# A change to a kernel

A Trainium2 kernel in Tile for eight cores. Each change is traced through the code before it is run; then its result is given, and at the end why.

## The inputs

From the reference program:

~~~python
kernel_name = 'mk_adj_resnorm_d2_adj_r2_a3da42'
~~~

The reference program's inputs, by name, type and shape, before any split over the cores:

~~~text
x: bfloat16 [4096, 64]
adj: bfloat16 [4096, 4096]
L0_gnn_W_gat: bfloat16 [64, 64]
L0_gnn_a_gat: bfloat16 [128, 1]
L0_gnn_w_ih_e: bfloat16 [192, 128]
L0_gnn_w_hh_e: bfloat16 [192, 64]
L0_gnn_b_ih_e: bfloat16 [192]
L0_gnn_b_hh_e: bfloat16 [192]
L0_gnn_w_ih_n: bfloat16 [192, 64]
L0_gnn_w_hh_n: bfloat16 [192, 64]
L0_gnn_b_ih_n: bfloat16 [192]
L0_gnn_b_hh_n: bfloat16 [192]
L1_gnn_t: bfloat16 [1]
~~~

## The kernel

This version passes the check below.

~~~python
import contextlib
import concourse.bass as bass
from concourse import mybir
from concourse.masks import make_identity
BF = mybir.dt.bfloat16
F32 = mybir.dt.float32
ALU = mybir.AluOpType
ACT = mybir.ActivationFunctionType
NEG = 9000000000000000.0
EPS = 1e-5
NT = 4
GROUPS = [list(range(8))]
EIGHTS = [(0, 8), (8, 16), (16, 24), (24, 32)]
HALVES = [(0, 16), (16, 32)]
LOADS = {0: EIGHTS, 1: EIGHTS, 2: HALVES, 3: HALVES}
PIECES = [LOADS, LOADS, {t: EIGHTS for t in range(NT)}]
ORDER = """
mn0.0@DVE rl0.0@DVE mp0.0@DVE M3.0.0@PE M2.0.0@PE T.w@PE mn1.0@DVE M3.1.0@PE M0.0.0@PE wh1@ACT mp1.0@DVE M1.1.0@PE
wh0@DVE T.wg@PE M0.1.0@PE rl1.0@DVE M1.0.0@PE wh2@ACT wgT@DVE M2.1.0@PE pu@PE mn0.8@DVE M3.0.8@PE uu@ACT mp0.8@DVE
T.x@PE M1.0.8@PE xT@ACT M0.0.8@PE mark0.8@POOL mark1.0@POOL mark0.0@POOL M3.1.8@PE mn1.8@DVE mark1.8@POOL rl1.8@ACT
pgx.2@PE mp1.8@DVE pgx.1@PE pgx.0@PE M0.1.8@PE rl0.8@ACT M2.1.8@PE M1.1.8@PE mark0.16@POOL rl0.16@DVE M3.0.16@PE
dh@POOL cf0@DVE T.i@PE cf1@POOL mp0.16@DVE M2.0.8@PE cf3@POOL winT@ACT cf2@DVE M2.0.16@PE df@POOL ndh@DVE xd.3@DVE
nf1@POOL M0.0.16@PE xx.3@DVE rl1.16@ACT M3.1.16@PE mn1.16@DVE pc@PE mn0.16@DVE M1.1.16@PE mark1.16@POOL mp1.16@DVE
nf0@POOL D1.1@PE D3.1@PE D0.1@PE wc@ACT D2.1@PE M1.0.16@PE M0.1.16@PE M2.1.16@PE mn0.24@DVE rl0.24@ACT M3.0.24@PE
mark0.24@POOL nf3@POOL mp0.24@DVE D0.0@PE D2.0@PE D1.0@PE M1.0.24@PE D3.0@PE M0.0.24@PE mn1.24@DVE rl1.24@ACT
M2.0.24@PE mp1.24@DVE mark1.24@POOL T.e@PE nf2@POOL M3.1.24@PE s_b.0@DVE M0.1.24@PE f1.0@DVE wieT@ACT ng.0@DVE T1.0@PE
f0.0@DVE M2.1.24@PE sT.0@ACT M1.1.24@PE fl2.0@DVE fk.0@DVE gs.0@PE mx.0@DVE s_b.1@ACT mark2.0@POOL M3.2.0@PE mp2.0@DVE
rl2.0@ACT D3.2@PE T1.1@PE D1.2@PE D2.2@PE D0.2@PE M3.2.8@PE mn2.0@DVE M0.2.8@PE sT.1@ACT M0.2.0@PE ex.0@ACT f1.1@DVE
M2.2.0@PE rl2.8@ACT f0.1@DVE exd.0@POOL M1.2.0@PE den.0@DVE ng.1@DVE fl2.1@DVE ri.0@DVE gs.1@PE M1.2.8@PE fk.1@DVE
ww.0@POOL mx.1@DVE M3.2.24@PE mp2.16@DVE mark2.16@POOL ex.1@ACT M3.2.16@PE g1.0@ACT M2.2.8@PE exd.1@POOL rl2.16@ACT
den.1@DVE gb.0@DVE M0.2.24@PE ri.1@DVE rl2.24@DVE T2.0@PE ww.1@POOL T3.0@PE M0.2.16@PE mn2.16@DVE gT.0@ACT M2.2.24@PE
gb.1@ACT M2.2.16@PE g1.1@ACT mark3.0@POOL mp3.0@DVE rl3.0@ACT gg.0@PE M1.2.16@PE M1.2.24@PE mn3.0@DVE T2.1@PE
M0.3.0@PE th.0@ACT D0.3@PE M0.3.8@PE f1.2@DVE rl3.8@ACT D1.3@PE M1.3.8@PE f0.2@DVE zz.0@POOL t1.0@DVE T3.1@PE
M2.3.0@PE fl2.2@DVE ng.2@DVE np.0@DVE D2.3@PE M1.3.0@PE mark3.16@POOL mp3.16@DVE fk.2@POOL gT.1@ACT pgx.3@PE
enter@POOL nn.0@ACT gg.1@PE s_b.2@ACT M2.3.8@PE mx.2@DVE mn3.16@DVE th.1@ACT M0.3.16@PE ex.2@ACT T1.2@PE M0.3.24@PE
zz.1@ACT t1.1@DVE exd.2@POOL sT.2@ACT M1.3.24@PE den.2@DVE dn.0@POOL np.1@DVE M1.3.16@PE ri.2@DVE rl3.16@DVE nn.1@ACT
M3.3.0@PE ww.2@POOL s_b.3@ACT rl3.24@DVE D3.3@PE zd.0@POOL M3.3.8@PE g1.2@ACT T1.3@PE f1.3@DVE gb.2@ACT M2.3.16@PE
f0.3@DVE s1.0@POOL sT.3@ACT T2.2@PE ng.3@DVE T3.2@PE gs.2@PE fl2.3@DVE gs.3@PE dn.1@POOL gT.2@ACT fk.3@DVE M3.3.24@PE
s2.0@DVE mx.3@DVE the.3@ACT gg.2@PE y1.0@DVE ex.3@ACT M3.3.16@PE zd.1@POOL t1e.3@DVE th.2@ACT M2.3.24@PE den.3@DVE
npe.3@DVE y.0@POOL zze.3@ACT ri.3@DVE exd.3@DVE nne.3@ACT s1.1@POOL t1.2@DVE zz.2@ACT ww.3@DVE np.2@DVE dne.3@POOL
gb.3@ACT g1.3@DVE nn.2@ACT s2.1@POOL st.0@DVE T2.3@PE zde.3@POOL T3.3@PE mv.0@DVE dn.2@DVE y1.1@ACT qv.0@DVE gT.3@ACT
s1e.3@POOL zd.2@DVE y.1@DVE rs.0@POOL gg.3@PE s1.2@DVE xe.3@ACT st.1@DVE thn.3@ACT s2.2@DVE thz.3@ACT b0.3@POOL
mv.1@DVE y1.2@ACT t1n.3@DVE qv.1@POOL zx.3@DVE omd.3@ACT nb.0@POOL npn.3@DVE y.2@DVE rs.1@POOL nnn.3@ACT base.3@DVE
st.2@DVE out.0@ACT mm.3@DVE mv.2@DVE nb.1@POOL y.3@DVE qv.2@DVE send0@POOL st.3@DVE out.1@ACT rs.2@POOL mv.3@DVE
qv.3@DVE send1@POOL rs.3@POOL out.2@DVE send2@POOL out.3@DVE send3@POOL
"""
def input_shard_spec():
    return {"adj": (("core_a", "core_b", "hbm"), None)}
class Op:
    def __init__(self, name, engs, deps, fn, take=None, give=None, bank=None):
        self.name, self.engs, self.deps, self.fn, self.take, self.give, self.bank = name, engs, deps, fn, take, give, bank
class Graph:
    def __init__(self):
        self.ops = {}
    def add(self, name, engs, deps, fn, **kw):
        assert name not in self.ops, name
        self.ops[name] = op = Op(name, engs, [d for d in deps if d is not None], fn, **kw)
        return op
def kernel(tc, ins, outs):
    nc = tc.nc
    adj, x = ins["adj"], ins["x"]
    out = outs[0]
    E = mybir.EngineType
    with contextlib.ExitStack() as stack:
        cp = stack.enter_context(tc.sbuf_pool(name="const", bufs=1))
        bp = stack.enter_context(tc.psum_pool(name="bank", bufs=1))
        tp = stack.enter_context(tc.psum_pool(name="tr", bufs=2))
        stack.enter_context(tc.manual_schedule(engines={E.PE, E.DVE, E.Activation, E.SP, E.Pool}))
        def sb(name, shape, dt=F32):
            return cp.tile(shape, dt, name=name)
        aT = [sb(f"aT{t}", [128, 32, 128], BF) for t in range(NT)]
        xq = sb("xq", [128, 32, 66], BF)
        x_v = x[:, :].rearrange("(k p) f -> p k f", p=128)
        wieT = sb("wieT", [128, 192], BF)
        nhalf = sb("nhalf", [128, 1])
        warm = sb("warm", [128, 128], BF)
        tl = sb("tl", [128, 1])
        wh = sb("wh", [128, 512], BF)
        xT = sb("xT", [128, 4, 128], BF)
        xo = sb("xo", [128, 4, 128], BF)
        wgT = sb("wgT", [128, 128], BF)
        wg = sb("wg", [128, 128], BF)
        av = sb("av", [128, 2], BF)
        wnat = sb("wnat", [128, 3, 2, 128], BF)
        wien = sb("wien", [128, 2, 128], BF)
        wc = sb("wc", [128, 192], BF)
        gab = sb("gab", [128, NT, 2, 128], BF)
        nc.vector.memset(warm[:], 0.0)
        nc.vector.memset(nhalf[:], -0.5)
        nc.vector.memset(wnat[:, 0:2], 0.0)
        nc.vector.memset(wnat[:, 2], 0.0)
        nc.vector.memset(wg[:], 0.0)
        nc.vector.memset(av[:], 0.0)
        nc.vector.memset(wien[:], 0.0)
        nc.vector.memset(xo[:], 0.0)
        nc.vector.memset(xo[:, :, 64:66], 1.0)
        nc.vector.memset(wh[:], 0.0)
        nc.vector.memset(xq[:, :, 64:65], 1.0)
        nc.vector.memset(gab[:], 0.0)
        def load_x(queue, k0, k1):
            queue.dma_start(out=xq[:, k0:k1, 0:64], in_=x_v[:, k0:k1, :])
        def load_a(t, k0, k1):
            nc.sync.dma_start_transpose(out=aT[t][:, k0:k1, :],
                                        in_=adj[128 * t:128 * (t + 1), 128 * k0:128 * k1])
        load_x(nc.scalar, 0, 8)
        nc.scalar.activation(tl[:], nhalf[:], ACT.Tanh)
        nc.scalar.dma_start(out=wg[0:64, 0:64], in_=ins["L0_gnn_W_gat"][:, :])
        nc.scalar.dma_start(out=av[0:64, :], in_=ins["L0_gnn_a_gat"][:, :].rearrange("(c p) o -> p (c o)", p=64))
        db = sb("db", [128, 4], BF)
        pid = nc.scalar.partition_id()
        nc.scalar.dma_start(out=xo[:, :, 0:64],
                            in_=x[bass.ds(pid * 512, 512), :].rearrange("(t p) f -> p t f", t=4))
        for piece in EIGHTS:
            load_a(0, *piece)
            load_a(1, *piece)
            if piece[1] < 32:
                load_x(nc.sync, piece[1], piece[1] + 8)
        nc.sync.dma_start(out=wien[0:96], in_=ins["L0_gnn_w_ih_e"][:, :].rearrange("(c p) f -> p c f", p=96))
        for t in (2, 3):
            for piece in HALVES:
                load_a(t, *piece)
        def load_w(n):
            nc.gpsimd.dma_start(out=wnat[0:96, n, :, 0:64],
                                in_=ins["L0_gnn_" + ("w_hh_e", "w_hh_n", "w_ih_n")[n]][:, :]
                                .rearrange("(c p) f -> p c f", p=96))
        load_w(0)
        load_w(1)
        idb = sb("idb", [128, 128], BF)
        make_identity(nc, idb[:])
        bias = {k: ins["L0_gnn_" + k][:].rearrange("(o f) -> o f", o=1)
                for k in ("b_ih_e", "b_hh_e", "b_ih_n", "b_hh_n")}
        nc.gpsimd.dma_start(out=wh[64:65, 0:192], in_=bias["b_ih_e"])
        nc.gpsimd.dma_start(out=wh[64:65, 192:384], in_=bias["b_ih_n"])
        nc.gpsimd.dma_start(out=wh[65:66, 0:128], in_=bias["b_hh_e"][:, 0:128])
        nc.gpsimd.dma_start(out=wh[65:66, 192:320], in_=bias["b_hh_n"][:, 0:128])
        nc.gpsimd.dma_start(out=wh[65:66, 384:448], in_=bias["b_hh_e"][:, 128:192])
        nc.gpsimd.dma_start(out=wh[65:66, 448:512], in_=bias["b_hh_n"][:, 128:192])
        pid = nc.gpsimd.partition_id()
        nc.gpsimd.dma_start(out=db[:], in_=adj[:, :].flatten()[bass.ds(pid * 512, 512, 4097)]
                            .rearrange("(t p) -> p t", p=128))
        load_w(2)
        B = [bp.tile([128, 512], F32, name=f"B{i}") for i in range(6)]
        for i in range(31):
            nc.tensor.matmul(B[5][:, 0:128], warm[:], warm[:], start=(i == 0), stop=(i == 30),
                             skip_group_check=True)
        g = Graph()
        add = g.add
        V, S, P, G = "DVE", "ACT", "PE", "POOL"
        def dv(n, mode=1, ptr=0):
            return (66 + n / mode) / 960 + 0.061 * ptr
        def ac(n, psum=True, ptr=0):
            return (n + (60 if psum else 112)) / 1200 + 0.093 * ptr
        def pe(n):
            return n / 1950 + 0.001
        def copy(eng, dst, src):
            nc.scalar.copy(dst, src) if eng == S else nc.vector.tensor_copy(dst, src)
        def copier(n):
            return {V: dv(n), S: ac(n)}
        ve = {V: nc.vector, G: nc.gpsimd}
        df, dh = sb("df", [128, 4]), sb("dh", [128, 4])
        cf = sb("cf", [128, 4, 4], BF)
        nf = [sb(f"nf{t}", [128, 4, 128], BF) for t in range(NT)]
        small = {V: 0.071, G: 0.185}
        for f, arg in enumerate(((0.0, -1.0, ALU.is_gt, ALU.mult), (0.0, -1.0, ALU.is_lt, ALU.mult),
                                 (-1.0, 0.0, ALU.mult, ALU.min), (-1.0, None, ALU.mult))):
            add(f"cf{f}", small, ["land db"], lambda e, f=f, arg=arg: ve[e].tensor_scalar(cf[:, f, :], db[:], *arg))
        for t in range(NT):
            add(f"nf{t}", {G: 1.0}, [f"cf{f}" for f in range(4)], lambda e, t=t: nc.gpsimd.tensor_tensor(
                nf[t][:], idb[:].unsqueeze(1).to_broadcast([128, 4, 128]),
                cf[:, :, t].unsqueeze(2).to_broadcast([128, 4, 128]), ALU.mult))
        add("df", small, ["land db"], lambda e: ve[e].tensor_copy(df[:], db[:]))
        ndh = sb("ndh", [128, 4])
        add("ndh", small, ["land db"], lambda e: ve[e].tensor_scalar(ndh[:], db[:], -0.5, None, ALU.mult))
        add("dh", small, ["land db"], lambda e: ve[e].tensor_scalar(dh[:], db[:], 0.5, None, ALU.mult))
        winT = sb("winT", [128, 192], BF)
        uu = sb("uu", [128, 195])
        pt = {}
        def tr(key, shape, dt=BF):
            pt[key] = tp.tile(shape, dt, name="tr")
            return pt[key]
        def f_w(e):
            pw = tr("w", [128, 2, 2, 128])
            for n in range(2):
                for c in range(2):
                    nc.tensor.transpose(pw[:, n, c, :], wnat[:, n, c, :], idb[:])
        add("T.w", {P: pe(512)}, ["land wnat.0"], f_w, take="tr")
        whv = wh[0:64, 0:384].rearrange("p (n f) -> p n f", n=2)
        whn = wh[0:64, 384:512].rearrange("p (n f) -> p n f", n=2)
        add("wh0", copier(192), ["T.w"], lambda e: copy(e, whv[:, :, 0:96], pt["w"][0:64, :, 0, 0:96]), bank=6)
        add("wh1", copier(64), ["T.w"], lambda e: copy(e, whv[:, :, 96:128], pt["w"][0:64, :, 1, 0:32]), bank=6)
        add("wh2", copier(128), ["T.w", "wh0", "wh1"], lambda e: copy(e, whn, pt["w"][0:64, :, 1, 32:96]), bank=6,
            give="tr")
        def f_i(e):
            pi = tr("i", [128, 2, 128])
            for c in range(2):
                nc.tensor.transpose(pi[:, c, :], wnat[:, 2, c, :], idb[:])
        add("T.i", {P: pe(256)}, ["land wnat.2"], f_i, take="tr")
        add("winT", copier(192), ["T.i"], lambda e: copy(
            e, winT[:].rearrange("p (c f) -> p c f", c=2), pt["i"][:, :, 0:96]), give="tr")
        def f_x(e):
            px = tr("x", [128, 4, 128])
            for s in range(4):
                nc.tensor.transpose(px[:, s, :], xo[:, s, :], idb[:])
        add("T.x", {P: pe(512)}, ["land xo"], f_x, take="tr")
        add("xT", copier(512), ["T.x"], lambda e: copy(e, xT[:], pt["x"][:]), give="tr")
        add("T.wg", {P: pe(128)}, ["land wg"], lambda e: nc.tensor.transpose(
            tr("wg", [128, 128])[:], wg[:], idb[:]), take="tr")
        add("wgT", copier(128), ["T.wg"], lambda e: copy(e, wgT[:], pt["wg"][:]), give="tr")
        def f_e(e):
            pwe = tr("e", [128, 2, 128])
            for c in range(2):
                nc.tensor.transpose(pwe[:, c, :], wien[:, c, :], idb[:])
        add("T.e", {P: pe(256)}, ["land wien"], f_e, take="tr")
        add("wieT", copier(192), ["T.e"], lambda e: copy(
            e, wieT[:].rearrange("p (c f) -> p c f", c=2), pt["e"][:, :, 0:96]), give="tr")
        add("pc", {P: pe(192)}, ["wgT", "winT"], lambda e: nc.tensor.matmul(
            tr("c", [128, 192], F32)[:], wgT[:], winT[:], start=True, stop=True), take="tr")
        add("wc", copier(192), ["pc"], lambda e: copy(e, wc[:], pt["c"][:]), give="tr")
        def f_u(e):
            pu = tr("u", [128, 195], F32)
            for s in range(3):
                nc.tensor.matmul(pu[:, 65 * s:65 * (s + 1)], av[:, s % 2:s % 2 + 1].to_broadcast([128, 128]), wgT[:, 0:65],
                                 start=True, stop=True, skip_group_check=True)
        add("pu", {P: pe(195)}, ["wgT", "land av"], f_u, take="tr")
        add("uu", {S: ac(195)}, ["pu"], lambda e: nc.scalar.mul(uu[:], pt["u"][:], -1.0), give="tr")
        LO = (0, 65, 130, 194)
        WD = (65, 65, 64, 64)
        bank = {0: (0, 0, 0, 0), 1: (1, 1, 1, 1), 2: (2, 2, 2, 2), 3: (0, 0, 1, 4)}
        pgb = {0: 3, 1: 4, 2: 5, 3: 3}
        FREE = {b: [] for b in range(6)}
        def acc(t, f):
            return B[bank[t][f]][:, LO[f]:LO[f] + WD[f]]
        def masks(t):
            for f, nm in enumerate(("mp", "mn", "rl")):
                dst = sb(f"{nm}{t}", [128, 32, 128], BF)
                fn[f, t] = dst
                for k0, k1 in PIECES[f][t]:
                    n = (k1 - k0) * 128
                    src_land = [f"land aT{t}.{a}" for a, b in LOADS[t] if a < k1 and b > k0]
                    def go(e, f=f, t=t, dst=dst, k0=k0, k1=k1):
                        src = aT[t][:, k0:k1, :]
                        if f == 0:
                            nc.vector.tensor_scalar(dst[:, k0:k1, :], src, 0.0, None, ALU.is_gt)
                        elif f == 1:
                            nc.vector.tensor_scalar(dst[:, k0:k1, :], src, 0.0, None, ALU.is_lt)
                        elif e == S:
                            nc.scalar.activation(dst[:, k0:k1, :], src, ACT.Relu)
                        else:
                            ve[e].tensor_scalar(dst[:, k0:k1, :], src, 0.0, None, ALU.max)
                    add(f"{nm}{t}.{k0}", {V: dv(n, 4)} if f < 2 else {V: dv(n, 4), S: ac(n, False), G: n / 353}, src_land, go)
        fn = {}
        main = {}
        def products(t):
            opened = {}
            for h in range(0, 32, 8):
                for f in (3, 0, 1, 2) if t < NT - 1 else (0, 1, 2, 3):
                    b = bank[t][f]
                    opens = b not in opened
                    if f == 3:
                        dep = [f"land aT{t}.{a}" for a, e in LOADS[t] if a < h + 8 and e > h]
                    else:
                        dep = [f"{('mp', 'mn', 'rl')[f]}{t}.{a}" for a, e in PIECES[f][t] if a < h + 8 and e > h]
                    def go(e, t=t, f=f, h=h, opens=opens):
                        for k in range(h, h + 8):
                            lhsT = aT[t][:, k, :] if f == 3 else fn[f, t][:, k, :]
                            nc.tensor.matmul(acc(t, f), lhsT, xq[:, k, 0:WD[f]], start=opens and k == h,
                                             stop=False, skip_group_check=True)
                    name = f"M{f}.{t}.{h}"
                    add(name, {P: 0.2645},
                        dep + [f"land xq.{h}"] + (FREE[b] if opens else [opened[b]]), go, bank=b)
                    opened.setdefault(b, name)
                    main.setdefault((t, f), []).append(name)
            for f in range(4):
                def go(e, t=t, f=f):
                    nc.tensor.matmul(acc(t, f), nf[t][:, f, :], xo[:, t, 0:WD[f]], start=False, stop=False,
                                     skip_group_check=True)
                add(f"D{f}.{t}", {P: pe(WD[f])}, ["land xo", f"nf{t}", opened[bank[t][f]]], go, bank=bank[t][f])
                main[t, f].append(f"D{f}.{t}")
        mine = sb("mine", [128, 4, 64], BF)
        every = sb("every", [32, 4, 8, 256], BF)
        def tail(t):
            last = t == NT - 1
            def W(name, shape, dt=F32):
                return sb(f"{name}{t}", shape, dt)
            pg = B[pgb[t]]
            pn = B[bank[t][0]][:, 0:130].rearrange("p (c f) -> p c f", c=2)
            accP = B[bank[t][0]][:, 0:130]
            cnt = pn[:, :, 64]
            x_t = xo[:, t, 0:64]
            def op(name, engs, deps, fnc, **kw):
                add(f"{name}.{t}", engs, [d if isinstance(d, str) and (" " in d or d in g.ops) else f"{d}.{t}"
                                          for d in deps], fnc, **kw)
            def bop(b, *args):
                op(*args, bank=b)
            PN = main[t, 0] + main[t, 1]
            if bank[t][0] == bank[t][2]:
                PN = PN + main[t, 2] + main[t, 3]
            bop(pgb[t], "pgx", {P: pe(512)}, ["xT", "land wh", "wh0", "wh1", "wh2"] + FREE[pgb[t]], lambda e: nc.tensor.matmul(
                pg[:], xT[:, t, :], wh[:], start=True, stop=False, skip_group_check=True))
            s_b, sT = W("s_b", [128, 2, 64], BF), W("sT", [128, 128], BF)
            bop(bank[t][0], "s_b", copier(128), PN, lambda e: copy(e, s_b[:], pn[:, :, 0:64]))
            op("T1", {P: pe(128)}, ["s_b"], lambda e: nc.tensor.transpose(
                tr(("s", t), [128, 128])[:], s_b[:].rearrange("p c f -> p (c f)"), idb[:]), take="tr")
            op("sT", copier(128), ["T1"], lambda e: copy(e, sT[:], pt["s", t][:]), give="tr")
            bop(pgb[t], "gs", {P: pe(192)}, ["sT", "pgx", "wieT"], lambda e: nc.tensor.matmul(
                pg[:, 0:192], sT[:], wieT[:], start=False, stop=False, skip_group_check=True))
            fe = W("fe", [128, 2])
            jk = [W(f"jk{c}_", [128, 130]) for c in range(2)]
            for c in range(2):
                bop(bank[t][0], f"f{c}", {V: dv(130)}, PN + ["uu"], lambda e, c=c: nc.vector.scalar_tensor_tensor(
                    jk[c][:], accP, 1.0, uu[:, 65 * c:65 * c + 130], ALU.mult, ALU.mult, accum_out=fe[:, c:c + 1]))
            ng, fl2, fk, mx = W("ng", [128, 2]), W("fl2", [128, 2]), W("fk", [128, 2]), W("mx", [128, 1])
            bop(bank[t][0], "ng", {V: dv(2)}, PN, lambda e: nc.vector.tensor_scalar(ng[:], cnt, 0.0, NEG, ALU.is_le, ALU.mult))
            op("fl2", {V: dv(2)}, ["f0", "f1"], lambda e: nc.vector.scalar_tensor_tensor(
                fl2[:], fe[:], 0.2, fe[:], ALU.mult, ALU.min))
            op("fk", {V: dv(2), G: 0.142}, ["fl2", "ng"], lambda e: ve[e].tensor_tensor(fk[:], fl2[:], ng[:], ALU.add))
            op("mx", {V: dv(2)}, ["fk"], lambda e: nc.vector.scalar_tensor_tensor(
                mx[:], fk[:, 0:1], NEG, fk[:, 1:2], ALU.min, ALU.min))
            ex = W("ex", [128, 3])
            op("ex", {S: ac(2, False, 1)}, ["mx"], lambda e: nc.scalar.activation(
                ex[:, 1:3], fk[:], ACT.Exp, bias=mx[:], scale=-1.0))
            den, jk2, ri, ww = W("den", [128, 1]), W("jk2", [128, 2]), W("ri", [128, 1]), W("ww", [128, 3])
            bop(bank[t][0], "den", {V: dv(2)}, ["ex"], lambda e: nc.vector.scalar_tensor_tensor(
                jk2[:], cnt, 1.0, ex[:, 1:3], ALU.max, ALU.mult, accum_out=den[:]))
            op("exd", {V: 0.07, G: 0.142}, ["ex"], lambda e: ve[e].tensor_tensor(
                ex[:, 0:1], ex[:, 1:2], ex[:, 2:3], ALU.subtract))
            op("ri", {V: dv(6)}, ["den"], lambda e: nc.vector.reciprocal(ri[:], den[:]))
            op("ww", {V: 0.131, G: 0.262}, ["ri", "exd"], lambda e: ve[e].tensor_scalar(
                ww[:], ex[:], ri[:], None, ALU.mult))
            gT = W("gT", [128, 128], BF)
            def scaled(name, c, f, deps):
                def go(e, dst=gab[:, t, c, 0:64]):
                    if e == S:
                        nc.scalar.activation(dst, acc(t, f), ACT.Copy, scale=ww[:, 2 * c:2 * c + 1])
                    else:
                        nc.vector.tensor_scalar(dst, acc(t, f), ww[:, 2 * c:2 * c + 1], None, ALU.mult)
                bop(bank[t][f], name, {S: ac(64, True, 1), V: dv(64, 1, 1)}, ["ww"] + deps, go)
            RA = main[t, 2] + main[t, 3]
            scaled("g1", 0, 2, RA if bank[t][2] == bank[t][3] else main[t, 2])
            scaled("gb", 1, 3, RA if bank[t][2] == bank[t][3] else main[t, 3])
            def f_t2(e, c):
                if c == 0:
                    tr(("g", t), [128, 128], F32)
                nc.tensor.matmul(pt["g", t][:], gab[:, t, c, :], idb[:], start=(c == 0), stop=(c == 1),
                                 skip_group_check=True)
            op("T2", {P: pe(128)}, ["g1"], lambda e: f_t2(e, 0), take="tr")
            op("T3", {P: pe(128)}, ["gb", "T2"], lambda e: f_t2(e, 1))
            op("gT", copier(128), ["T3"], lambda e: copy(e, gT[:], pt["g", t][:]), give="tr")
            th, t1, npre, nn = (W(n, [128, 2, s]) for n, s in (("th", 128), ("t1", 64), ("npre", 64), ("nn", 64)))
            pg2 = pg[:, 0:384].rearrange("p (a f) -> p a f", a=2)
            pgh = pg[:, 384:512].rearrange("p (a f) -> p a f", a=2)
            dn, zd, s1 = (W(n, [128, 2, 64]) for n in ("dn", "zd", "s1"))
            y = W("y", [128, 64])
            def gru(a, b, sfx, deps):
                s, n = slice(a, b), b - a
                if sfx == "n":
                    for c, nm in ((0, "thn"), (64, "thz")):
                        bop(pgb[t], nm, {S: ac(64)}, deps, lambda e, c=c: nc.scalar.activation(
                            th[:, s, c:c + 64], pg2[:, s, c:c + 64], ACT.Tanh, scale=0.5))
                else:
                    bop(pgb[t], "th" + sfx, {S: ac(128 * n)}, deps, lambda e: nc.scalar.activation(
                        th[:, s, :], pg2[:, s, 0:128], ACT.Tanh, scale=0.5))
                bop(pgb[t], "t1" + sfx, {V: dv(64 * n)}, ["th" + sfx], lambda e: nc.vector.scalar_tensor_tensor(
                    t1[:, s, :], th[:, s, 0:64], 1.0, pgh[:, s, :], ALU.add, ALU.mult))
                bop(pgb[t], "np" + sfx, {V: dv(64 * n)}, ["t1" + sfx], lambda e: nc.vector.scalar_tensor_tensor(
                    npre[:, s, :], t1[:, s, :], 0.5, pg2[:, s, 128:192], ALU.mult, ALU.add))
                op("nn" + sfx, {S: ac(64 * n, False)}, ["np" + sfx], lambda e: nc.scalar.activation(
                    nn[:, s, :], npre[:, s, :], ACT.Tanh))
            zz = W("zz", [128, 2, 64])
            def blend(a, b, sfx):
                s, n = slice(a, b), b - a
                def f_zz(e):
                    if e == S:
                        nc.scalar.activation(zz[:, s, :], th[:, s, 64:128], ACT.Copy, bias=0.5, scale=0.5)
                    else:
                        ve[e].tensor_scalar(zz[:, s, :], th[:, s, 64:128], 0.5, 0.5, ALU.mult, ALU.add)
                op("zz" + sfx, {G: 0.124 + 0.067 * n, S: ac(64 * n, False), V: dv(64 * n, 2)}, ["th" + sfx], f_zz)
                tt = {V: dv(64 * n), G: 0.14 + 0.135 * n}
                op("dn" + sfx, tt, ["nn" + sfx, "land xo"], lambda e: ve[e].tensor_tensor(
                    dn[:, s, :], x_t.unsqueeze(1).to_broadcast([128, n, 64]), nn[:, s, :], ALU.subtract))
                op("zd" + sfx, tt, ["dn" + sfx, "zz" + sfx], lambda e: ve[e].tensor_tensor(
                    zd[:, s, :], zz[:, s, :], dn[:, s, :], ALU.mult))
                op("s1" + sfx, tt, ["zd" + sfx], lambda e: ve[e].tensor_tensor(
                    s1[:, s, :], zd[:, s, :], nn[:, s, :], ALU.add))
            gg = lambda e: nc.tensor.matmul(pg[:, 192:384], gT[:], wc[:], start=False, stop=True,
                                            skip_group_check=True)
            if not last:
                bop(pgb[t], "gg", {P: pe(192)}, ["gT", "gs", "wc"], gg)
                gru(0, 2, "", ["gg"])
                blend(0, 2, "")
                s2 = W("s2", [128, 64])
                op("s2", {V: dv(64), G: 0.275}, ["s1"], lambda e: ve[e].tensor_tensor(
                    s2[:], s1[:, 0, :], s1[:, 1, :], ALU.add))
                y1 = W("y1", [128, 64])
                def f_y1(e):
                    if e == S:
                        nc.scalar.activation(y1[:], s2[:], ACT.Copy, scale=df[:, t:t + 1])
                    else:
                        ve[e].tensor_scalar(y1[:], s2[:], df[:, t:t + 1], None, ALU.mult)
                op("y1", {V: dv(64, 2, 1), G: 0.414, S: ac(64, False, 1)}, ["s2", "df"], f_y1)
                op("y", {V: dv(64), G: 0.275}, ["y1", "land xo"], lambda e: ve[e].tensor_tensor(
                    y[:], y1[:], x_t, ALU.add))
            else:
                gru(0, 1, "e", ["gs"])
                blend(0, 1, "e")
                xe, xd, xx, omd, zx, b0, base, mm = (
                    W(n, [128, 64]) for n in ("xe", "xd", "xx", "omd", "zx", "b0", "base", "mm"))
                tt = {V: dv(64), G: 0.275}
                def both(name, dst, a, b, alu, deps):
                    op(name, tt, deps, lambda e: ve[e].tensor_tensor(dst[:], a, b, alu))
                def scaled_by(name, dst, src, by, deps):
                    def go(e):
                        if e == S:
                            nc.scalar.activation(dst[:], src, ACT.Copy, scale=by)
                        else:
                            ve[e].tensor_scalar(dst[:], src, by, None, ALU.mult)
                    op(name, {V: dv(64, 2, 1), G: 0.414, S: ac(64, False, 1)}, deps, go)
                scaled_by("xd", xd, x_t, dh[:, t:t + 1], ["dh", "land xo"])
                both("xx", xx, xd[:], x_t, ALU.add, ["xd"])
                scaled_by("xe", xe, s1[:, 0, :], df[:, t:t + 1], ["s1e", "df"])
                both("b0", b0, xe[:], xx[:], ALU.add, ["xe", "xx"])
                bop(pgb[t], "gg", {P: pe(192)}, ["gT", "gs", "npe", "wc"], gg)
                gru(1, 2, "n", ["gg"])
                def f_omd(e):
                    if e == S:
                        nc.scalar.activation(omd[:], th[:, 1, 64:128], ACT.Identity, bias=ndh[:, t:t + 1],
                                             scale=dh[:, t:t + 1])
                    else:
                        nc.vector.tensor_scalar(omd[:], th[:, 1, 64:128], 1.0, dh[:, t:t + 1], ALU.subtract, ALU.mult)
                op("omd", {V: dv(64, 1, 1), S: 0.333}, ["thz", "dh", "ndh"], f_omd)
                both("zx", zx, th[:, 1, 64:128], xd[:], ALU.mult, ["thz", "xd"])
                both("base", base, zx[:], b0[:], ALU.add, ["zx", "b0"])
                op("mm", {V: dv(64)}, ["nnn", "omd"], lambda e: nc.vector.tensor_tensor(
                    mm[:], omd[:], nn[:, 1, :], ALU.mult))
                op("y", {V: dv(64)}, ["mm", "base"], lambda e: nc.vector.tensor_tensor(
                    y[:], base[:], mm[:], ALU.subtract))
            st, mv, qv, rs = W("st", [128, 6]), W("mv", [128, 2]), W("qv", [128, 1]), W("rs", [128, 1])
            op("st", {V: dv(64)}, ["y"], lambda e: nc.vector.bn_stats(st[:], y[:]))
            op("mv", {V: dv(8)}, ["st"], lambda e: nc.vector.bn_aggr(mv[:], st[:]))
            op("qv", {V: 0.07, G: 0.151}, ["mv"], lambda e: ve[e].tensor_scalar(
                qv[:], mv[:, 1:2], (0.81 + EPS) / 0.81, EPS * EPS / 0.81, ALU.mult, ALU.add))
            op("rs", {G: 0.505}, ["qv"], lambda e: hold.update(rs=nc.gpsimd.tensor_tensor(rs[:], qv[:], nhalf[:], ALU.pow).ins.name))
            if t < 2:
                nb = W("nb", [128, 1])
                op("nb", {V: 0.131, G: 0.233}, ["rs"], lambda e: ve[e].tensor_scalar(
                    nb[:], mv[:, 0:1], rs[:], -1.0, ALU.mult, ALU.mult))
                op("out", {S: 0.333}, ["nb"], lambda e: nc.scalar.activation(
                    mine[:, t, :], y[:], ACT.Identity, bias=nb[:], scale=rs[:]))
            else:
                op("out", {V: 0.223, G: 0.55}, ["rs"], lambda e: ve[e].tensor_scalar(
                    mine[:, t, :], y[:], mv[:, 0:1], rs[:], ALU.subtract, ALU.mult))
        hold = {}
        for t in range(NT):
            masks(t)
            products(t)
            tail(t)
            FREE[bank[t][0]] = [f"{n}.{t}" for n in ("s_b", "f0", "f1", "ng", "den", "g1", "gb")]
            FREE[pgb[t]] = [f"{n}.{t}" for n in (("npe", "npn") if t == NT - 1 else ("np", "th", "t1"))]
        marks = []
        for t in range(NT):
            for k0, k1 in LOADS[t]:
                def go(e, n=len(marks), src=aT[t][0:32, k1 - 1, 127:128]):
                    nc.gpsimd.tensor_copy(every[:, 0, 0, n:n + 1], src)
                add(f"mark{t}.{k0}", {G: 0.124}, [f"land aT{t}.{k0}"], go)
                marks.append(f"mark{t}.{k0}")
        def enter(e):
            hold["cc"] = stack.enter_context(
                tc.collective(replica_groups=GROUPS, shared_outs=[every[:]], sems=NT))
        add("enter", {G: 1.19}, marks, enter)
        out_v = out[:, :].rearrange("(r t q a) f -> t q r (a f)", r=8, t=4, a=4)
        def send(e, t):
            cc = hold["cc"]
            inc = cc.remote_dma_broadcast_einops(every[:, t], mine[:, t, :], remote_sem=cc.sems[t],
                                                 repeat="R (q a) f -> S q R (a f)", sizes={"a": 4})
            cc.wait_inc(cc.sems[t], inc, acquire=[every[:, t]])
            if t < NT - 1:
                return
            for i in range(NT):
                store = nc.sync.dma_start(out=out_v[i], in_=every[:, i])
                if i == 0:
                    tc.add_manual_dep(store.ins, hold["rs"], mybir.DependencyInfo(
                        mybir.DependencyClass.Sync, mybir.DependencyReason.DATA))
        for t in range(NT):
            add(f"send{t}", {G: 0.1}, [f"out.{t}", "enter"] + [f"send{t - 1}"] * (t > 0), lambda e, t=t: send(e, t))
        eng = dict(part.split("@") for part in ORDER.split())
        for name in eng:
            g.ops[name].fn(eng[name])
        assert len(eng) == len(g.ops)
~~~

## The check

Each version is built for the chip and then run in the instruction-level simulator with its race detector on. The run must end, and the outputs must be finite and agree with the reference within bounds. A version can fail by a data race, a semaphore race, a deadlock, NaN or inf, wrong values, a read of memory that it has not written, or a refusal by the build. The simulator fills memory that was never written with NaN and refuses most reads of bytes that still belong to an earlier tile. Tile gives a tile its slot at its first write; tiles of one tag take their slots in the order in which the code first writes them, while other ready work may be reordered; a deadlock over slots is found when the kernel is built. The race detector takes semaphore waits and drains, with what follows from them, as order. Queue order serves between TensorE's matmuls and transposes, except in the row-tile case below; on another engine it does not order a compute instruction's write after an earlier compute instruction's read, whatever the distance. It also counts as data races, when nothing orders them, two engines on one PSUM bank and 32-partition quadrant, reads included; two matmuls from different row tiles of one tiling mode into one bank and quadrant; and two Pool instructions in which different Q7 cores both read or both write the same 16 partitions, the cores being counted from each operand's start partition. A wait on an engine's compute instruction covers its earlier compute instructions. Most reads of SBUF or PSUM bytes last written under another tensor's name are refused, padding included.

## Change 1, to the kernel above

~~~diff
--- before.py
+++ after.py
@@ -8,6 +8,8 @@
 ACT = mybir.ActivationFunctionType
 NEG = 9000000000000000.0
 EPS = 1e-5
+K = (0.81 / (0.81 + EPS)) ** 0.5
+E2 = EPS * EPS / (0.81 + EPS)
 NT = 4
 GROUPS = [list(range(8))]
 EIGHTS = [(0, 8), (8, 16), (16, 24), (24, 32)]
@@ -38,11 +40,11 @@
 f0.3@DVE s1.0@POOL sT.3@ACT T2.2@PE ng.3@DVE T3.2@PE gs.2@PE fl2.3@DVE gs.3@PE dn.1@POOL gT.2@ACT fk.3@DVE M3.3.24@PE
 s2.0@DVE mx.3@DVE the.3@ACT gg.2@PE y1.0@DVE ex.3@ACT M3.3.16@PE zd.1@POOL t1e.3@DVE th.2@ACT M2.3.24@PE den.3@DVE
 npe.3@DVE y.0@POOL zze.3@ACT ri.3@DVE exd.3@DVE nne.3@ACT s1.1@POOL t1.2@DVE zz.2@ACT ww.3@DVE np.2@DVE dne.3@POOL
-gb.3@ACT g1.3@DVE nn.2@ACT s2.1@POOL st.0@DVE T2.3@PE zde.3@POOL T3.3@PE mv.0@DVE dn.2@DVE y1.1@ACT qv.0@DVE gT.3@ACT
+gb.3@ACT g1.3@DVE nn.2@ACT s2.1@POOL st.0@DVE T2.3@PE zde.3@POOL T3.3@PE mv.0@DVE dn.2@DVE y1.1@ACT gT.3@ACT
 s1e.3@POOL zd.2@DVE y.1@DVE rs.0@POOL gg.3@PE s1.2@DVE xe.3@ACT st.1@DVE thn.3@ACT s2.2@DVE thz.3@ACT b0.3@POOL
-mv.1@DVE y1.2@ACT t1n.3@DVE qv.1@POOL zx.3@DVE omd.3@ACT nb.0@POOL npn.3@DVE y.2@DVE rs.1@POOL nnn.3@ACT base.3@DVE
-st.2@DVE out.0@ACT mm.3@DVE mv.2@DVE nb.1@POOL y.3@DVE qv.2@DVE send0@POOL st.3@DVE out.1@ACT rs.2@POOL mv.3@DVE
-qv.3@DVE send1@POOL rs.3@POOL out.2@DVE send2@POOL out.3@DVE send3@POOL
+mv.1@DVE y1.2@ACT t1n.3@DVE zx.3@DVE omd.3@ACT nb.0@POOL rk.0@POOL npn.3@DVE y.2@DVE rs.1@POOL nnn.3@ACT base.3@DVE
+st.2@DVE out.0@ACT mm.3@DVE mv.2@DVE yc.2@DVE nb.1@POOL rk.1@POOL y.3@DVE send0@POOL st.3@DVE out.1@ACT rs.2@POOL
+mv.3@DVE yc.3@DVE send1@POOL rs.3@POOL out.2@DVE send2@POOL out.3@DVE send3@POOL
 """
 def input_shard_spec():
     return {"adj": (("core_a", "core_b", "hbm"), None)}
@@ -437,18 +439,24 @@
             st, mv, qv, rs = W("st", [128, 6]), W("mv", [128, 2]), W("qv", [128, 1]), W("rs", [128, 1])
             op("st", {V: dv(64)}, ["y"], lambda e: nc.vector.bn_stats(st[:], y[:]))
             op("mv", {V: dv(8)}, ["st"], lambda e: nc.vector.bn_aggr(mv[:], st[:]))
-            op("qv", {V: 0.07, G: 0.151}, ["mv"], lambda e: ve[e].tensor_scalar(
-                qv[:], mv[:, 1:2], (0.81 + EPS) / 0.81, EPS * EPS / 0.81, ALU.mult, ALU.add))
-            op("rs", {G: 0.505}, ["qv"], lambda e: hold.update(rs=nc.gpsimd.tensor_tensor(rs[:], qv[:], nhalf[:], ALU.pow).ins.name))
+            def f_rs(e):
+                i = nc.gpsimd.tensor_scalar(rs[:], mv[:, 1:2], E2, -0.5, ALU.add, ALU.pow)
+                hold.update(rs=i.ins.name)
+            op("rs", {G: 0.505}, ["mv"], f_rs)
             if t < 2:
-                nb = W("nb", [128, 1])
+                nb, rk = W("nb", [128, 1]), W("rk", [128, 1])
                 op("nb", {V: 0.131, G: 0.233}, ["rs"], lambda e: ve[e].tensor_scalar(
-                    nb[:], mv[:, 0:1], rs[:], -1.0, ALU.mult, ALU.mult))
-                op("out", {S: 0.333}, ["nb"], lambda e: nc.scalar.activation(
-                    mine[:, t, :], y[:], ACT.Identity, bias=nb[:], scale=rs[:]))
+                    nb[:], mv[:, 0:1], rs[:], -K, ALU.mult, ALU.mult))
+                op("rk", {V: 0.07, G: 0.151}, ["rs"], lambda e: ve[e].tensor_scalar(
+                    rk[:], rs[:], K, None, ALU.mult))
+                op("out", {S: 0.333}, ["nb", "rk"], lambda e: nc.scalar.activation(
+                    mine[:, t, :], y[:], ACT.Identity, bias=nb[:], scale=rk[:]))
             else:
-                op("out", {V: 0.223, G: 0.55}, ["rs"], lambda e: ve[e].tensor_scalar(
-                    mine[:, t, :], y[:], mv[:, 0:1], rs[:], ALU.subtract, ALU.mult))
+                yc = W("yc", [128, 64])
+                op("yc", {V: dv(64, 1, 1), G: 0.5}, ["mv"], lambda e: ve[e].tensor_scalar(
+                    yc[:], y[:], mv[:, 0:1], K, ALU.subtract, ALU.mult))
+                op("out", {V: dv(64), G: 0.275}, ["yc", "rs"], lambda e: ve[e].tensor_tensor(
+                    mine[:, t, :], yc[:], rs[:].to_broadcast([128, 64]), ALU.mult))
         hold = {}
         for t in range(NT):
             masks(t)
~~~

### Trace

1. The diff, hunk by hunk.
 - Module constants: `K = (0.81 / (0.81 + EPS)) ** 0.5` and `E2 = EPS * EPS / (0.81 + EPS)`.
 - `ORDER`: `qv.0` to `qv.3` go; `rk.0`, `rk.1` on POOL and `yc.2`, `yc.3` on DVE come.
 - `tail`: the op `qv` is removed. `rs` becomes a Pool `tensor_scalar` of `mv[:, 1:2]`, still recorded in `hold`.
 - t < 2: new tile `rk` [128, 1] fp32; `nb` uses `-K`; `out` scales by `rk`.
 - t >= 2: new tile `yc` [128, 64] fp32; `out` becomes a `tensor_tensor` of `yc` with broadcast `rs`.
 - No PSUM bank, collective semaphore, or tag in the `tr` pool is touched.

2. Constants and scope. `K` and `E2` are module globals. Inside `kernel`, `E = mybir.EngineType` is another name, and nothing in the code assigns `K`; the loops use lower-case `k`. `f_rs` closes over `rs` and `mv`, which are locals of one call `tail(t)`, so each t keeps its own tiles. `hold` is assigned in `kernel` before the loop that calls `tail`, and `f_rs` runs later still. The local `i` in `f_rs` shadows nothing it needs. Closed.

3. Algebra for t < 2. Before, q = var·(0.81+EPS)/0.81 + EPS²/0.81, which equals ((0.81+EPS)/0.81)·(var + EPS²/(0.81+EPS)). So q^-0.5 = K·(var+E2)^-0.5 with exactly the new `K` and `E2`. New rs = (var+E2)^-0.5. `nb` = mean·rs·(−K) and `rk` = rs·K, so `out` = y·rs·K − mean·rs·K, the old result. K is about 1 − 6.2e-6, so a slip here would hardly show, but there is none. The sign of `nb` is kept by `-K`.

4. Algebra for t >= 2. `yc` = (y − mean)·K by `ALU.subtract, ALU.mult`, in the operand order that the old `out` used. `out` = yc·rs = (y − mean)·K·rs. Same value. Could the power meet zero or a negative base? E2 is about 1.23e-10, a normal fp32 number, and variance from `bn_aggr` is not negative up to rounding. The old q also rested on an offset of 1.23e-10, so the margin at zero variance is the same. No NaN follows.

5. Order string, by count. Four names leave (`qv.0`, `qv.1`, `qv.2`, `qv.3`) and four come (`rk.0`, `rk.1`, `yc.2`, `yc.3`). In `g.ops`, `qv` loses four entries; `rk` adds two since it lies under `if t < 2`, and `yc` adds two in the else. `assert len(eng) == len(g.ops)` holds. The changed lines against the old: after `y1.1@ACT` comes `gT.3@ACT`; after `t1n.3@DVE` come `zx.3`, `omd.3`, `nb.0`, `rk.0`, `npn.3`; then `st.2 out.0 mm.3 mv.2 yc.2 nb.1 rk.1 y.3 send0 st.3 out.1 rs.2`, then `mv.3 yc.3 send1 rs.3 out.2 send2 out.3 send3`. No other op is lost or doubled.

6. Is each value written before its first read in trace order?
 - t = 0: `mv.0`, then `rs.0`, `nb.0`, `rk.0`, `out.0`.
 - t = 1: `mv.1`, `rs.1`, `nb.1`, `rk.1`, `out.1`.
 - t = 2: `y.2`, `st.2`, `mv.2`, `yc.2`, later `rs.2`, `out.2`.
 - t = 3: `y.3`, `st.3`, `mv.3`, `yc.3`, `rs.3`, `out.3`.
 Every read finds its bytes written under that tile's name. `rk` is written whole [128, 1], `yc` whole [128, 64], and `mv[:, 1:2]` is inside the [128, 2] tile.

7. Dependency names in `op`. "mv", "rs", "rk", "yc", "nb" are not themselves keys of `g.ops`, so each becomes e.g. `rk.0`. They steer nothing at emission, since the final loop goes by `ORDER` and calls `fn` only. Waits come from the tile accesses.

8. Cross-engine and same-engine order. `mv` is written by DVE and now read directly by Pool in `rs`; before, for t = 0, DVE `qv.0` lay between, and for t = 1 Pool `qv.1` read `mv` directly. The tile accesses give the wait. `rs` to `nb` and `rk` on Pool is a read after write on one engine; all operands start at partition 0, so each Q7 core reads its own 16 partitions, and the access history still records it. `nb.0` and `rk.0` both read `rs` with the same core mapping, so the cross-core read race does not arise. `out.0` on ACT reads `nb` and `rk`, both written by Pool with `rk` later; a wait on `rk` covers both. `out.2` on DVE reads `yc` (DVE) and `rs` (Pool). The Trainium skill's page on VectorE warns that the pipeline drain does not make a same-engine read after write safe; the tile history of `yc` supplies that wait, the same kind as `st` to `mv`. `yc`, `rk` and `rs` are written once each, so no write follows an earlier read.

9. Operand legality.
 - `rs`: Pool, SBUF input and output, two immediates, `ALU.add` then `ALU.pow`. Pool already runs `ALU.pow` as a `tensor_tensor` in the old line; the Trainium skill does not say whether the `tensor_scalar` form with `pow` is barred on Pool. The ALU op type is one enumeration shared by both forms, so a refusal is possible but nothing printed points to it. This is the least certain new instruction.
 - `yc`: pointer scalar `mv[:, 0:1]` plus immediate `K`. `nb` has long mixed a pointer with an immediate.
 - `out` for t >= 2: DVE, two SBUF inputs both starting in quadrant 0, so the hang condition on differing quadrants on the VectorE page is not met. `rs[:].to_broadcast([128, 64])` broadcasts [128, 1] along the free dim, the form used on `av` in `f_u`. The output is bf16 in SBUF, not PSUM, and is not an accumulation.
 - `rk` as `scale=` of an activation is fp32 [128, 1], as `rs` was.

10. Left-over tiles. `qv` is still created by `W("qv", [128, 1])` but no longer written or read. A tile takes its slot at its first write, so it holds no slot and has no reader that could find NaN. `nhalf` remains written by a memset and read by the early `ACT.Tanh`. Growth is two [128, 64] fp32 tiles (256 bytes each) and two [128, 1] tiles; small.

11. The manual dependency. `hold.update(rs=i.ins.name)` needs the builder's return to carry `.ins`, as `tensor_tensor` and `dma_start` do here. `rs.3` is emitted last of the four and before `send3`, so `hold["rs"]` names `rs.3` when the store is made. Can it close a cycle? The store waits for `rs.3`, which waits for `mv.3`, none of which waits for the store. On Pool, `send0`, `send1`, `rs.3`, `send2`, `send3` stand in the old relative order; `rk.1` comes before `send0` and depends only on `rs.1`. No cycle, and the increments on `cc.sems` are unaltered.

12. Weighing. The algebra is exact, the order string balances, each new tile is written before it is read, and the sends are as they were. The riskiest new access is the Pool `tensor_scalar(rs[:], mv[:, 1:2], E2, -0.5, ALU.add, ALU.pow)`: its read of `mv` closes by `mv.t` standing ahead of `rs.t` in `ORDER` with a tracked access, while its legality rests on `pow` already running on Pool. The forecast is a pass, with a small remainder for a refusal of that form.

Verdict before the run: it passes the check (chance of passing: 90 in 100).

### Result

The version was refused by the build.

~~~text
AssertionError: tensor_scalar on nc.gpsimd: op0=add and op1=pow must each be one of bypass, add, subtract, mult, max, min, is_equal, is_gt, is_ge, is_le, is_lt, the Pool engine's TENSOR_SCALAR op set (neuron-cc: NCC_IXCG966 "Instruction engine check failed (Pool)"; a bit-vector op pair is a Vector-engine-only form there, NCC_IBIR766). not_equal and the bit-vector ops run on nc.vector.tensor_scalar; divide, pow, mod and abs_max on neither engine's tensor_scalar
~~~

## Trying a fix

The build refuses a `tensor_scalar` on `nc.gpsimd` with op0=add and op1=pow: `pow` is outside the Pool set, and the message bars it on `nc.vector.tensor_scalar` too. The change brought this form in `f_rs`, for all four tiles. Step 9 doubted it but left it open; the old `pow` on Pool was a `tensor_tensor`, a different form. A repair must supply (var + `E2`)^-0.5 without `pow` in any `tensor_scalar`. Inside `f_rs`, Pool can add `E2` into the left-over `qv` tile and raise it by `nhalf` with the accepted `tensor_tensor`. Dropping `E2` would remove the guard at zero variance; restoring the op `qv` would undo the shortened `ORDER`. `hold` must name the `pow`. No other printed `tensor_scalar` uses it.

~~~diff
--- before.py
+++ after.py
@@ -441,5 +441,6 @@
             op("mv", {V: dv(8)}, ["st"], lambda e: nc.vector.bn_aggr(mv[:], st[:]))
             def f_rs(e):
-                i = nc.gpsimd.tensor_scalar(rs[:], mv[:, 1:2], E2, -0.5, ALU.add, ALU.pow)
+                nc.gpsimd.tensor_scalar(qv[:], mv[:, 1:2], E2, None, ALU.add)
+                i = nc.gpsimd.tensor_tensor(rs[:], qv[:], nhalf[:], ALU.pow)
                 hold.update(rs=i.ins.name)
             op("rs", {G: 0.505}, ["mv"], f_rs)
~~~

Both Pool forms are legal: `add` is in the listed set, and the `tensor_tensor` with `pow` ran before. `qv` and `rs` are [128, 1] and start at partition 0, so each core stays on its own partitions, and the access from `qv` to `rs` is tracked. `ORDER` and the op count stay equal, and `K` still gives the old value. The small remainder is a second refusal or race in `rk`, `yc` or the broadcast in `out`, hidden until now. Chance of passing: 93 in 100.

The patched version passed the check.

The run confirms that the Pool `tensor_scalar` with `add` followed by the Pool `tensor_tensor` with `pow` passes the check; the patched version was not run on a chip. The patch cures the fault. It gives up the single Pool instruction that was to make `rs` from `mv`: an addition and a power again run for each of the four tiles, as `qv` and `rs` did before the change. It keeps `K`, `E2`, `rk`, `yc` and the changed `ORDER`. That string is not shortened, as the try said: four names left it and four came. The addition alone could also stand on DVE.

## Why change 1 failed

The message gives the rule: each ALU op of a `tensor_scalar` has to be in the set for that form on that engine. An op accepted in a `tensor_tensor` is no evidence for it. Before the change the lines were protected by a split: `qv` did its `mult` and `add` in a `tensor_scalar`, and the power stood apart, with the exponent read from `nhalf`.

On a chip. The build refuses this version, so no program exists and nothing reaches a chip.

The trace in hindsight. Step 9 went wrong. It picked out the right instruction and allowed for a refusal, but discounted it on "The ALU op type is one enumeration shared by both forms, so a refusal is possible but nothing printed points to it". A shared enumeration was taken as a shared set of legal ops. Step 12 repeated this: "its legality rests on `pow` already running on Pool".

That evidence was for `tensor_tensor` only. Before the change, the printed `tensor_scalar` calls that may run on Pool used mult, add, subtract, min, max or a comparison. `pow` stood once, in a `tensor_tensor` whose exponent was the memset tile `nhalf`. An exponent read from a tile, where an immediate would have been shorter, was a hint to doubt the immediate form, though no proof, since `nhalf` also feeds the early `ACT.Tanh`.

A smaller slip: step 5's listing of the new order passes over `y.2`, `rs.1`, `nnn.3` and `base.3` between `npn.3` and `st.2`. Its count of four out and four in is right, and so is the assert. The algebra of steps 3 and 4 holds, and the patched version passed with `K` and `E2` unchanged. No second fault showed.

To carry over. When a change puts an ALU op into a `tensor_scalar`, as first or second op, or moves the instruction to another engine, check each op against the set for that instruction form on that engine.
